# Start-up order, placement of the down-weight ternarisation, and a dedicated path for the last token tile

A Trainium2 kernel in raw Bass, reviewed for correctness before it was run.

## The reference

~~~python
import numpy as np
import jax
import jax.numpy as jnp
def _softmax(x, axis=-1):
    return jax.nn.softmax(x, axis=axis)
def _gelu(x):
    return jax.nn.gelu(x, approximate=True)
def _silu(x):
    return jax.nn.silu(x)
def _sigmoid(x):
    return jax.nn.sigmoid(x)
def _layernorm(x, axis=-1, eps=1e-05):
    m = jnp.mean(x, axis=axis, keepdims=True)
    v = jnp.var(x, axis=axis, keepdims=True)
    return (x - m) / jnp.sqrt(v + eps)
def _scatter_add(tgt, idx, src, axis=0):
    return tgt.at[idx].add(src)
def _segment_sum(src, seg, n):
    return jax.ops.segment_sum(src, seg, n)
kernel_name = 'mk_cond_seq_d1_seqx_r4_0b3fc7'
def setup_inputs(seed: int=0):
    np.random.seed(seed)
    _w = jnp.asarray
    def _rec_inputs():
        import jax
        import jax.numpy as jnp
        _rk = jax.random.key(seed)
        x = -0.0003929 + 0.9999 * jax.random.normal(jax.random.fold_in(_rk, 1), (128, 64, 256), jnp.float32)
        _lenS = 64 - jax.random.randint(jax.random.fold_in(_rk, 7), (128,), 0, max(1, 64 // 4) + 1, jnp.int32)
        _lenS2 = 64 - jax.random.randint(jax.random.fold_in(_rk, 8), (128,), 0, max(1, 64 // 4) + 1, jnp.int32)
        cond_256 = -0.0209273 + 1.04763 * jax.random.normal(jax.random.fold_in(_rk, 11), (128, 64), jnp.float32)
        return (x, cond_256)
    x, cond_256 = _rec_inputs()
    def _L0_cond_setup():
        import jax, jax.numpy as jnp
        import numpy as np
        EPS = 1e-06
        def act_quant(x):
            scale = 127.0 / jnp.clip(jnp.max(jnp.abs(x), axis=-1, keepdims=True), 1e-05, None)
            return jnp.clip(jnp.round(x * scale), -128.0, 127.0) / scale
        def weight_quant(w):
            scale = 1.0 / jnp.clip(jnp.mean(jnp.abs(w)), 1e-05, None)
            return jnp.clip(jnp.round(w * scale), -1.0, 1.0) / scale
        key = jax.random.key(seed)
        k0, k1, k2, k3, k4 = jax.random.split(key, 5)
        B, S, D, FF, C = (4, 1024, 256, 1024, 64)
        return {'x': jax.random.normal(k0, (B, S, D), jnp.float32), 'cond': jax.random.normal(k1, (B, C), jnp.float32), 'norm_w': jax.random.normal(k2, (D, C), jnp.float32) * 0.02, 'up_w': jax.random.normal(k3, (2 * FF, D), jnp.float32) * 0.02, 'down_w': jax.random.normal(k4, (D, FF), jnp.float32) * 0.02}
    _L0_cond_all = _L0_cond_setup()
    _L0_cond_in = {k: v for k, v in _L0_cond_all.items() if k in ('norm_w', 'up_w', 'down_w')}
    del _L0_cond_all
    return {'x': x, 'cond_256': cond_256, 'L0_cond_norm_w': _L0_cond_in['norm_w'], 'L0_cond_up_w': _L0_cond_in['up_w'], 'L0_cond_down_w': _L0_cond_in['down_w']}
def reference(x, cond_256, L0_cond_norm_w, L0_cond_up_w, L0_cond_down_w):
    import jax
    import jax.numpy as jnp
    def _L0_cond_ref(x, cond, norm_w, up_w, down_w):
        import jax, jax.numpy as jnp
        import numpy as np
        EPS = 1e-06
        def act_quant(x):
            scale = 127.0 / jnp.clip(jnp.max(jnp.abs(x), axis=-1, keepdims=True), 1e-05, None)
            return jnp.clip(jnp.round(x * scale), -128.0, 127.0) / scale
        def weight_quant(w):
            scale = 1.0 / jnp.clip(jnp.mean(jnp.abs(w)), 1e-05, None)
            return jnp.clip(jnp.round(w * scale), -1.0, 1.0) / scale
        scale = cond @ norm_w.T + 1.0
        ms = jnp.mean(x * x, axis=-1, keepdims=True)
        h = x * (scale[:, None, :] * jax.lax.rsqrt(ms + EPS))
        u = h @ up_w.T
        val, gate = jnp.split(u, 2, axis=-1)
        h = val * jax.nn.gelu(gate, approximate=False)
        hq = h + jax.lax.stop_gradient(act_quant(h) - h)
        wq = down_w + jax.lax.stop_gradient(weight_quant(down_w) - down_w)
        y = hq @ wq.T
        return y + x
    x = _L0_cond_ref(x, cond_256, L0_cond_norm_w, L0_cond_up_w, L0_cond_down_w)
    return x
_drawn_inputs = setup_inputs
def setup_inputs(seed=0):
    import zlib
    import numpy as np
    out = dict(_drawn_inputs(seed))
    spreads = {}
    factors = {'cond_256': 8.0, 'L0_cond_norm_w': 8.0}
    for name, (base, spread) in spreads.items():
        noise = np.random.default_rng([zlib.crc32(name.encode()), seed]).standard_normal(out[name].shape)
        drawn = base * np.exp(spread * noise) if base else spread * noise
        out[name] = jnp.asarray(drawn.astype(out[name].dtype))
    for name, factor in factors.items():
        out[name] = (out[name] * factor).astype(out[name].dtype)
    return out
~~~

## The kernel before

This version passed the check below.

~~~python
import concourse.bass as bass
from concourse import mybir
from contextlib import ExitStack
UNROLL = 4
class Tile:
    def __init__(self, place, turn=0):
        self.place, self.turn = place, turn
        self.t = UNROLL * turn + place
        self.par = place % 2
        self.slot = place % UNROLL
        self.loads = turn + place // UNROLL + 1
    def before(self, n):
        return Tile(self.place - n, self.turn)
    def after(self, n):
        return Tile(self.place + n, self.turn)
    def has_before(self, n):
        return not isinstance(self.turn, int) or self.t >= n
def cond_bitlinear_ffn(nc: bass.Bass, x, condT, norm_wT, up_w, down_wT, out):
    fp32, fp16, bf16 = mybir.dt.float32, mybir.dt.float16, mybir.dt.bfloat16
    int16, int32 = mybir.dt.int16, mybir.dt.int32
    ALU, ACT, AX = mybir.AluOpType, mybir.ActivationFunctionType, mybir.AxisListType
    P = 128
    B, S, D = x.shape
    C = condT.shape[0]
    FF = up_w.shape[0] // 2
    KD = D // P
    NF = FF // P
    TOK = 512
    NG = TOK // P
    NT = B * S // TOK
    BT = TOK // S
    SP_B = P // BT
    VAL, GATE = 0, 1
    HALF = NG // 2
    PAIRS = NF // 2
    PARTS = [(0, 2), (2, 4), (4, 6), (6, 8)]
    EPS = 1e-6
    QMIN = 1e-5
    TINY = 1e-30
    W_TOP, H_TOP = 2.0 ** 14, 2.0 ** 10
    EXP_BITS = 0x7F800000
    x_tiles = x.rearrange("b s d -> (b s) d").rearrange("(t p n) d -> t p (n d)", p=P, n=NG)
    out_tiles = out.rearrange("b s d -> (b s) d").rearrange("(t p n) d -> t p (n d)", p=P, n=NG)
    ctx = ExitStack()
    with ctx:
        def sb(name, shape, dt):
            return ctx.enter_context(nc.sbuf_tensor(name, shape, dt))
        def pb(name, shape, dt=fp32):
            return ctx.enter_context(nc.psum_tensor(name, shape, dt))
        def sem(name):
            return ctx.enter_context(nc.semaphore(name))
        ident = sb("ident", [P, P], fp32)
        ones = sb("ones", [P, P], fp32)
        half_neg = sb("half_neg", [P, NG], fp32)
        eps = sb("eps", [P, NG], fp32)
        cond_sb = sb("cond_sb", [C, B], fp32)
        norm_sb = sb("norm_sb", [C, D], fp32)
        scaleT = sb("scaleT", [P, KD, B], fp32)
        smax = sb("smax", [P, 1], fp32)
        stop = sb("stop", [1, 4], fp32)
        spow = sb("spow", [P, 1], fp32)
        srec = sb("srec", [P, 1], fp32)
        w_nat = sb("w_nat", [P, NF, 2, D], fp32)
        wmax = sb("wmax", [P, NF, 2], fp32)
        wpow = sb("wpow", [P, NF, 2], fp32)
        wrec = sb("wrec", [P, NF, 2], fp32)
        comp = sb("comp", [P, NF, 2], fp32)
        w_hi = sb("w_hi", [P, NF, 2, KD, P], fp16)
        w_lo = sb("w_lo", [P, NF, 2, KD, P], fp16)
        table = sb("table", [P, 1], fp32)
        dw = sb("dw", [P, NF, D], fp32)
        dw_abs = sb("dw_abs", [P, NF, D], bf16)
        dw_int = sb("dw_int", [P, NF, D], int16)
        dw_q = sb("dw_q", [P, NF, D], bf16)
        dsum = sb("dsum", [P, 1], fp32)
        dmean = sb("dmean", [P, 1], fp32)
        drec = sb("drec", [P, 1], fp32)
        dmean127 = sb("dmean127", [P, 1], fp32)
        x_sb = sb("x_sb", [P, UNROLL, NG * D], fp32)
        squares_out = sb("squares_out", [P, NG, D], fp32)
        msq = sb("msq", [P, NG], fp32)
        msq_eps = sb("msq_eps", [P, NG], fp32)
        rms = sb("rms", [P, NG], fp32)
        xr = sb("xr", [P, NG, D], fp32)
        hT = sb("hT", [P, KD, TOK], fp32)
        h_hi = sb("h_hi", [P, 2, KD, TOK], fp16)
        h_lo = sb("h_lo", [P, 2, KD, TOK], fp16)
        gel = sb("gel", [P, 2, TOK], fp32)
        act_h = sb("act_h", [P, 2, NF, TOK], fp32)
        amax = sb("amax", [P, 2, TOK], fp32)
        amax_part = sb("amax_part", [P, len(PARTS), TOK], fp32)
        tmax = sb("tmax", [P, NG], fp32)
        tclip = sb("tclip", [P, NG], fp32)
        trec = sb("trec", [P, NG], fp32)
        qscale = sb("qscale", [P, NG], fp32)
        deq = sb("deq", [P, 2, NG], fp32)
        q_int = sb("q_int", [P, NF, TOK], int16)
        q_bf = sb("q_bf", [P, NF, TOK], bf16)
        y_sc = sb("y_sc", [P, 2, HALF * D], fp32)
        y_out = sb("y_out", [P, 2, NG * D], fp32)
        ps_gate = [pb(f"ps_gate{i}", [P, TOK]) for i in range(2)]
        ps_val = [pb(f"ps_val{i}", [P, TOK]) for i in range(2)]
        ps_xT = pb("ps_xT", [P, TOK])
        ps_mT = pb("ps_mT", [P, TOK])
        ps_sc = pb("ps_sc", [P, TOK])
        ps_y = pb("ps_y", [P, HALF * D])
        cond_loaded = sem("cond_loaded")
        w_loaded = [sem(f"w_loaded{c}") for c in range(NF)]
        dw_loaded = sem("dw_loaded")
        x_loaded = [sem(f"x_loaded{i}") for i in range(UNROLL)]
        y_stored = [sem(f"y_stored{i}") for i in range(2)]
        const_ready = sem("const_ready")
        rms_step = sem("rms_step")
        rms_ready = sem("rms_ready")
        hi_ready = sem("hi_ready")
        lo_ready = sem("lo_ready")
        y_summed = sem("y_summed")
        setup_step = sem("setup_step")
        wrec_ready = sem("wrec_ready")
        wsplit_ready = sem("wsplit_ready")
        smax_ready = sem("smax_ready")
        spow_ready = sem("spow_ready")
        comp_ready = sem("comp_ready")
        dsum_ready = sem("dsum_ready")
        dw_ready = sem("dw_ready")
        hT_ready = sem("hT_ready")
        h_ready = sem("h_ready")
        amax_ready = sem("amax_ready")
        part_ready = sem("part_ready")
        tmax_ready = sem("tmax_ready")
        tscale_step = sem("tscale_step")
        qscale_ready = sem("qscale_ready")
        qint_ready = sem("qint_ready")
        drec_ready = sem("drec_ready")
        table_ready = sem("table_ready")
        dwint_ready = sem("dwint_ready")
        wscaled_ready = sem("wscaled_ready")
        whi_ready = sem("whi_ready")
        msq_ready = sem("msq_ready")
        xr_ready = sem("xr_ready")
        gelu_ready = sem("gelu_ready")
        q_ready = sem("q_ready")
        y_scaled = sem("y_scaled")
        wT_ready = sem("wT_ready")
        scale_ready = sem("scale_ready")
        smaxT_ready = sem("smaxT_ready")
        spowB_ready = sem("spowB_ready")
        dtotal_ready = sem("dtotal_ready")
        xT_ready = sem("xT_ready")
        gate_ready = sem("gate_ready")
        val_ready = sem("val_ready")
        amaxT_ready = sem("amaxT_ready")
        qscaleB_ready = sem("qscaleB_ready")
        y_ready = sem("y_ready")
        W_BANKS = [ps_mT, ps_sc, ps_y]
        X0_BANKS = [ps_xT, ps_gate[1]]
        W_AHEAD = 2
        W_GROUPS = [(0, 1), (1, 2), (2, 4), (4, 6), (6, 8)]
        GROUPS_FIRST = 3
        TURNS = (NT - 4) // UNROLL
        assert (NT - 4) % UNROLL == 0 and TURNS >= 1
        block = ctx.enter_context(nc.Block())
        @block.sync
        def _(sp):
            sp.dma_start(x_sb[:, 0, :], x_tiles[0, :, :]).then_inc(x_loaded[0], 16)
            sp.dma_start(cond_sb[:, :], condT).then_inc(cond_loaded, 16)
            sp.dma_start(norm_sb[:, :], norm_wT).then_inc(cond_loaded, 16)
            w_chunks = up_w.rearrange("(s c p) d -> c p s d", s=2, p=P)
            for c in range(NF):
                sp.dma_start(w_nat[:, c, :, :], w_chunks[c, :, :, :]).then_inc(w_loaded[c], 16)
            sp.dma_start(x_sb[:, 1, :], x_tiles[1, :, :]).then_inc(x_loaded[1], 16)
            sp.dma_start(dw[:, :, :], down_wT.rearrange("(f p) d -> p f d", p=P)).then_inc(dw_loaded, 16)
            for t in range(2, UNROLL):
                sp.dma_start(x_sb[:, t, :], x_tiles[t, :, :]).then_inc(x_loaded[t], 16)
            def store_and_load(tile, load=True):
                sp.wait_ge(y_summed, 2 * tile.t + 2)
                sp.dma_start(out_tiles[bass.ds(tile.t, 1), :, :].rearrange("t p m -> p t m"),
                             y_out[:, tile.par:tile.par + 1, :]).then_inc(y_stored[tile.par], 16)
                if load:
                    sp.dma_start(x_sb[:, tile.slot:tile.slot + 1, :],
                                 x_tiles[bass.ds(tile.t + UNROLL, 1), :, :].rearrange("t p m -> p t m"))\
                        .then_inc(x_loaded[tile.slot], 16)
            with sp.Fori(0, NT // UNROLL - 1) as turn:
                for place in range(UNROLL):
                    store_and_load(Tile(place, turn))
            for t in range(NT - UNROLL, NT):
                store_and_load(Tile(t), load=False)
            for par in range(2):
                sp.wait_ge(y_stored[par], 16 * (NT // 2))
        @block.gpsimd
        def _(pool):
            nc.gpsimd.memset(ones[:, :], 1.0).then_inc(const_ready, 1)
            nc.gpsimd.memset(half_neg[:, :], -0.5).then_inc(const_ready, 1)
            nc.gpsimd.memset(eps[:, :], EPS).then_inc(const_ready, 1)
            nc.gpsimd.memset(ident[:, :], 0.0).then_inc(const_ready, 1)
            pool.wait_ge(const_ready, 4)
            nc.gpsimd.affine_select(out=ident[:, :], in_=ident[:, :], compare_op=ALU.not_equal, fill=1.0,
                                    base=0, pattern=[[-1, P]], channel_multiplier=1).then_inc(const_ready, 1)
            def rms_prep(tile):
                pool.wait_ge(msq_ready, tile.t + 1)
                nc.gpsimd.tensor_tensor(msq_eps[:, :], msq[:, :], eps[:, :], ALU.add).then_inc(rms_step, 1)
                pool.wait_ge(rms_step, tile.t + 1)
                nc.gpsimd.tensor_tensor(rms[:, :], msq_eps[:, :], half_neg[:, :], ALU.pow).then_inc(rms_ready, 1)
            def w_scale(c):
                group = [g for g, (lo, hi) in enumerate(W_GROUPS) if lo <= c < hi][0]
                pool.wait_ge(wrec_ready, group + 1)
                nc.gpsimd.tensor_tensor(w_nat[:, c, :, :], w_nat[:, c, :, :],
                                        wrec[:, c, :].unsqueeze(2).broadcast_to([P, 2, D]), ALU.mult)\
                    .then_inc(wscaled_ready, 1)
            def low_part(tile, k):
                if k == 0 and tile.has_before(2):
                    pool.wait_ge(val_ready, NF * (tile.t - 1))
                pool.wait_ge(hi_ready, KD * tile.t + k + 1)
                nc.gpsimd.tensor_tensor(h_lo[:, tile.par, k, :], hT[:, k, :], h_hi[:, tile.par, k, :],
                                        ALU.subtract).then_inc(lo_ready, 1)
            def sum_y(tile, half):
                if half == 0 and tile.has_before(2):
                    pool.wait_ge(y_stored[tile.par], 8 * (tile.t - tile.par))
                pool.wait_ge(y_scaled, 2 * tile.t + half + 1)
                cols = slice(half * HALF * D, (half + 1) * HALF * D)
                nc.gpsimd.tensor_tensor(y_out[:, tile.par, cols], y_sc[:, half, :], x_sb[:, tile.slot, cols],
                                        ALU.add).then_inc(y_summed, 1)
            def step(tile, post=True, prep=True, old=True):
                if prep:
                    rms_prep(tile.after(1))
                if old:
                    sum_y(tile.before(2), 1)
                if prep:
                    for k in range(KD):
                        low_part(tile.after(1), k)
                if post:
                    sum_y(tile.before(1), 0)
            w_scale(0)
            rms_prep(Tile(0))
            w_scale(1)
            w_scale(2)
            for k in range(KD):
                low_part(Tile(0), k)
            w_scale(3)
            rms_prep(Tile(1))
            for c in range(4, NF):
                w_scale(c)
            for k in range(KD):
                low_part(Tile(1), k)
            pool.wait_ge(dwint_ready, 1)
            nc.gpsimd.tensor_scalar(dw_q[:, :, :], dw_int[:, :, :], 1.0, -1.0, ALU.min, ALU.max).then_inc(dw_ready, 1)
            step(Tile(1), old=False)
            with pool.Fori(0, TURNS) as turn:
                for j in range(UNROLL):
                    step(Tile(2 + j, turn))
            step(Tile(NT - 2))
            step(Tile(NT - 1), prep=False)
            step(Tile(NT), prep=False)
            step(Tile(NT + 1), prep=False, post=False)
        @block.scalar
        def _(act):
            def squares(tile):
                if tile.has_before(1):
                    act.wait_ge(rms_ready, tile.t)
                act.wait_ge(x_loaded[tile.slot], 16 * tile.loads)
                for n in range(NG):
                    ins = nc.scalar.activation(squares_out[:, n, :], x_sb[:, tile.slot, n * D:(n + 1) * D], ACT.Square,
                                               scale=D ** -0.5, accum_out=msq[:, n:n + 1])
                ins.then_inc(msq_ready, 1)
            def scale_x(tile):
                if tile.has_before(1):
                    act.wait_ge(xT_ready, KD * tile.t)
                act.wait_ge(rms_ready, tile.t + 1)
                for n in range(NG):
                    ins = nc.scalar.activation(xr[:, n, :], x_sb[:, tile.slot, n * D:(n + 1) * D],
                                               ACT.Copy, scale=rms[:, n:n + 1])
                ins.then_inc(xr_ready, 1)
            def high_part(tile, k):
                if k == 0 and tile.has_before(2):
                    act.wait_ge(val_ready, NF * (tile.t - 1))
                    act.wait_ge(lo_ready, KD * (tile.t - 1))
                act.wait_ge(hT_ready, KD * tile.t + k + 1)
                nc.scalar.copy(h_hi[:, tile.par, k, :], hT[:, k, :]).then_inc(hi_ready, 1)
            def w_high(c):
                act.wait_ge(wT_ready, c + 1)
                nc.scalar.copy(w_hi[:, c, :, :, :].rearrange("p s k f -> p (s k f)"), W_BANKS[c % 3][:, :])\
                    .then_inc(whi_ready, 1)
            def gelu(tile, c):
                n = NF * tile.t + c
                if tile.has_before(1) or c >= 2:
                    act.wait_ge(h_ready, n - 1)
                act.wait_ge(gate_ready, n + 1)
                nc.scalar.activation(gel[:, c % 2, :], ps_gate[c % 2][:, :], ACT.Gelu,
                                     scale=comp[:, c, GATE:GATE + 1]).then_inc(gelu_ready, 1)
            def cast_q(tile, j):
                if tile.has_before(1):
                    act.wait_ge(y_ready, 2 * tile.t)
                act.wait_ge(qint_ready, PAIRS * tile.t + j + 1)
                nc.scalar.copy(q_bf[:, 2 * j:2 * j + 2, :], q_int[:, 2 * j:2 * j + 2, :]).then_inc(q_ready, 1)
            def scale_y(tile, half):
                if tile.has_before(1):
                    act.wait_ge(y_summed, 2 * tile.t + half - 1)
                act.wait_ge(y_ready, 2 * tile.t + half + 1)
                for g in range(HALF):
                    n = half * HALF + g
                    ins = nc.scalar.activation(y_sc[:, half, g * D:(g + 1) * D], ps_y[:, g * D:(g + 1) * D],
                                               ACT.Copy, scale=deq[:, tile.par, n:n + 1])
                ins.then_inc(y_scaled, 1)
            def step(tile, up=True, post=True, prep=True, old=True, first=False, second=False):
                for c in range(NF):
                    if c == 0 and old:
                        scale_y(tile.before(2), 1)
                    if c == NF - 1 and post:
                        scale_y(tile.before(1), 0)
                    if up:
                        gelu(tile, c)
                    if c == 0 and prep:
                        squares(tile.after(1))
                    if c == 1 and prep:
                        scale_x(tile.after(1))
                    if post:
                        for j in {2: [0], 3: [1, 2], 5: [3]}.get(c, []):
                            cast_q(tile.before(1), j)
                    if first and c + W_AHEAD < NF:
                        w_high(c + W_AHEAD)
                    if first and c == NF - 2:
                        act.wait_ge(dw_loaded, 16)
                        nc.scalar.activation(dw_abs[:, :, :], dw[:, :, :], ACT.Abs, accum_out=dsum[:, :])\
                            .then_inc(dsum_ready, 1)
                    if second and c == 0:
                        act.wait_ge(drec_ready, 1)
                        nc.scalar.activation(dw_int[:, :, :], dw[:, :, :], ACT.Copy, scale=drec[:, 0:1])\
                            .then_inc(dwint_ready, 1)
                    if c in (4, 6) and prep:
                        high_part(tile.after(1), (c - 4) // 2)
            act.wait_ge(const_ready, 2)
            nc.scalar.activation(table[:, :], half_neg[:, 0:1], ACT.Gelu).then_inc(table_ready, 1)
            squares(Tile(0))
            w_high(0)
            scale_x(Tile(0))
            w_high(1)
            for k in range(KD):
                high_part(Tile(0), k)
            act.wait_ge(comp_ready, len(W_GROUPS))
            step(Tile(0), post=False, old=False, first=True)
            step(Tile(1), old=False, second=True)
            with act.Fori(0, TURNS) as turn:
                for j in range(UNROLL):
                    step(Tile(2 + j, turn))
            step(Tile(NT - 2))
            step(Tile(NT - 1), prep=False)
            step(Tile(NT), up=False, prep=False)
            scale_y(Tile(NT - 1), 1)
        @block.vector
        def _(dve):
            count = [0]
            def chain(ins):
                count[0] += 1
                ins.then_inc(setup_step, 1)
                dve.wait_ge(setup_step, count[0])
            def scale_power(dst, src, top):
                chain(nc.vector.tensor_scalar(dst, src, TINY, 1.0 / top, ALU.max, ALU.mult))
                chain(nc.vector.tensor_scalar(dst.bitcast(int32), dst.bitcast(int32), EXP_BITS, None,
                                              ALU.bitwise_and))
            def w_scales(g):
                lo, hi = W_GROUPS[g]
                for c in range(lo, hi):
                    dve.wait_ge(w_loaded[c], 16)
                    ins = nc.vector.tensor_reduce(wmax[:, c, :], w_nat[:, c, :, :], AX.X, ALU.max,
                                                  apply_absolute_value=True)
                chain(ins)
                scale_power(wpow[:, lo:hi, :], wmax[:, lo:hi, :], W_TOP)
                nc.vector.reciprocal(wrec[:, lo:hi, :], wpow[:, lo:hi, :]).then_inc(wrec_ready, 1)
            def compensation(g):
                lo, hi = W_GROUPS[g]
                nc.vector.tensor_scalar(comp[:, lo:hi, :], wpow[:, lo:hi, :], spow[:, 0:1], None, ALU.mult)\
                    .then_inc(comp_ready, 1)
            def w_low(c):
                dve.wait_ge(whi_ready, c + 1)
                nc.vector.tensor_tensor(w_lo[:, c, :, :, :].rearrange("p s k f -> p (s k f)"), W_BANKS[c % 3][:, :],
                                        w_hi[:, c, :, :, :].rearrange("p s k f -> p (s k f)"), ALU.subtract)\
                    .then_inc(wsplit_ready, 1)
            def cond_scale():
                dve.wait_ge(scale_ready, 1)
                chain(nc.vector.tensor_scalar(scaleT[:, :, :], ps_xT[:, 0:KD * B].rearrange("p (k b) -> p k b", k=KD),
                                              1.0, None, ALU.add))
                nc.vector.tensor_reduce(smax[:, :], scaleT[:, :, :], AX.XY, ALU.max,
                                        apply_absolute_value=True).then_inc(smax_ready, 1)
            def cond_power():
                dve.wait_ge(smaxT_ready, 1)
                chain(nc.vector.tensor_reduce(stop[:, 0:1], ps_val[0][0:1, 0:P], AX.X, ALU.max))
                chain(nc.vector.tensor_scalar(stop[:, 1:2], stop[:, 0:1], TINY, 1.0 / H_TOP, ALU.max, ALU.mult))
                nc.vector.tensor_scalar(stop[:, 2:3].bitcast(int32), stop[:, 1:2].bitcast(int32), EXP_BITS, None,
                                        ALU.bitwise_and).then_inc(spow_ready, 1)
            def cond_apply():
                dve.wait_ge(spowB_ready, 1)
                chain(nc.vector.tensor_copy(spow[:, :], ps_val[1][:, 0:1]))
                chain(nc.vector.reciprocal(srec[:, :], spow[:, :]))
                chain(nc.vector.tensor_scalar(scaleT[:, :, :], scaleT[:, :, :], srec[:, 0:1], None, ALU.mult))
            def down_weight_mean():
                dve.wait_ge(dtotal_ready, 1)
                chain(nc.vector.tensor_scalar(dmean[:, :], ps_sc[:, 0:1], 1.0 / (D * FF), QMIN, ALU.mult, ALU.max))
                nc.vector.reciprocal(drec[:, :], dmean[:, :]).then_inc(drec_ready, 1)
                chain(nc.vector.tensor_scalar(dmean127[:, :], dmean[:, :], 1.0 / 127.0, None, ALU.mult))
            def scale_hT(tile, k):
                if tile.has_before(1):
                    dve.wait_ge(lo_ready, KD * (tile.t - 1) + k + 1)
                dve.wait_ge(xT_ready, KD * tile.t + k + 1)
                bank = X0_BANKS[k] if not tile.has_before(1) else ps_xT
                s = scaleT[:, k, bass.ds(BT * tile.t, BT)]
                s = s.unsqueeze(1).unsqueeze(3).broadcast_to([P, NG, BT, SP_B])
                nc.vector.tensor_tensor(hT[:, k, :].rearrange("p (n b s) -> p n b s", n=NG, b=BT),
                                        bank[:, :].rearrange("p (n b s) -> p n b s", n=NG, b=BT),
                                        s, ALU.mult).then_inc(hT_ready, 1)
            def combine(tile, c):
                n = NF * tile.t + c
                dve.wait_ge(gelu_ready, n + 1)
                dve.wait_ge(val_ready, n + 1)
                nc.vector.scalar_tensor_tensor(act_h[:, tile.par, c, :], ps_val[c % 2][:, :], comp[:, c, VAL:VAL + 1],
                                               gel[:, c % 2, :], ALU.mult, ALU.mult).then_inc(h_ready, 1)
            def part_max(tile, i):
                lo, hi = PARTS[i]
                dve.wait_ge(h_ready, NF * tile.t + hi)
                nc.vector.tensor_reduce(amax_part[:, i, :], act_h[:, tile.par, lo:hi, :].rearrange("p c t -> p t c"),
                                        AX.X, ALU.max, apply_absolute_value=True).then_inc(part_ready, 1)
                if i > 0:
                    so_far = amax_part[:, 0, :] if i == 1 else amax[:, tile.par, :]
                    if i > 1:
                        dve.wait_ge(amax_ready, (len(PARTS) - 1) * tile.t + i - 1)
                    dve.wait_ge(part_ready, len(PARTS) * tile.t + i + 1)
                    nc.vector.tensor_tensor(amax[:, tile.par, :], so_far, amax_part[:, i, :], ALU.max)\
                        .then_inc(amax_ready, 1)
            def token_scales(tile):
                dve.wait_ge(amaxT_ready, tile.t + 1)
                nc.vector.tensor_reduce(tmax[:, :], ps_mT[:, :].rearrange("p (n f) -> p n f", n=NG), AX.X,
                                        ALU.max).then_inc(tmax_ready, 1)
                dve.wait_ge(tmax_ready, tile.t + 1)
                nc.vector.tensor_scalar(tclip[:, :], tmax[:, :], QMIN, None, ALU.max).then_inc(tscale_step, 1)
                dve.wait_ge(tscale_step, 2 * tile.t + 1)
                nc.vector.reciprocal(trec[:, :], tclip[:, :]).then_inc(tscale_step, 1)
                nc.vector.tensor_scalar(deq[:, tile.par, :], tclip[:, :], dmean127[:, 0:1], None, ALU.mult)
                dve.wait_ge(tscale_step, 2 * tile.t + 2)
                nc.vector.tensor_scalar(qscale[:, :], trec[:, :], 127.0, None, ALU.mult).then_inc(qscale_ready, 1)
            def quantise(tile, j):
                if tile.has_before(1):
                    dve.wait_ge(q_ready, PAIRS * (tile.t - 1) + j + 1)
                dve.wait_ge(qscaleB_ready, tile.t + 1)
                nc.vector.tensor_tensor(q_int[:, 2 * j:2 * j + 2, :], act_h[:, tile.par, 2 * j:2 * j + 2, :],
                                        ps_sc[:, :].unsqueeze(1).broadcast_to([P, 2, TOK]), ALU.mult)\
                    .then_inc(qint_ready, 1)
            def step(tile, up=True, post=True, prep=True, first=False):
                for c in range(NF):
                    if up:
                        combine(tile, c)
                    if first and c + W_AHEAD < NF:
                        w_low(c + W_AHEAD)
                    if c == 0 and post:
                        token_scales(tile.before(1))
                    if post:
                        for j in {1: [0], 2: [1, 2], 4: [3]}.get(c, []):
                            quantise(tile.before(1), j)
                    if c in (3, 5) and prep:
                        scale_hT(tile.after(1), (c - 3) // 2)
                    if c % 2 == 1 and up:
                        part_max(tile, c // 2)
            w_scales(0)
            cond_scale()
            w_scales(1)
            cond_power()
            w_scales(2)
            cond_apply()
            w_low(0)
            for k in range(KD):
                scale_hT(Tile(0), k)
            w_low(1)
            for g in range(GROUPS_FIRST, len(W_GROUPS)):
                w_scales(g)
            for g in range(len(W_GROUPS)):
                compensation(g)
            dve.wait_ge(comp_ready, len(W_GROUPS))
            step(Tile(0), post=False, first=True)
            down_weight_mean()
            step(Tile(1))
            with dve.Fori(0, TURNS) as turn:
                for j in range(UNROLL):
                    step(Tile(2 + j, turn))
            step(Tile(NT - 2))
            step(Tile(NT - 1), prep=False)
            step(Tile(NT), up=False, prep=False)
        @block.tensor
        def _(pe):
            def transpose_x(tile, k):
                if k == 0:
                    pe.wait_ge(xr_ready, tile.t + 1)
                if tile.has_before(1):
                    pe.wait_ge(hT_ready, KD * tile.t + k)
                bank = ps_xT if tile.has_before(1) else X0_BANKS[k]
                for n in range(NG):
                    ins = nc.tensor.transpose(bank[:, n * P:(n + 1) * P], xr[:, n, k * P:(k + 1) * P], ident[:, :])
                ins.then_inc(xT_ready, 1)
            def transpose_w(c):
                pe.wait_ge(wscaled_ready, c + 1)
                if c >= 3:
                    pe.wait_ge(wsplit_ready, c - 2)
                for s in (VAL, GATE):
                    for k in range(KD):
                        col = (s * KD + k) * P
                        ins = nc.tensor.transpose(W_BANKS[c % 3][:, col:col + P], w_nat[:, c, s, k * P:(k + 1) * P],
                                                  ident[:, :])
                ins.then_inc(wT_ready, 1)
            def project(bank, tile, c, s, first):
                for k in range(KD):
                    if first:
                        pe.wait_ge(hi_ready, KD * tile.t + k + 1)
                    nc.tensor.matmul(bank, w_hi[:, c, s, k, :], h_hi[:, tile.par, k, :], start=(k == 0), stop=False)
                    nc.tensor.matmul(bank, w_lo[:, c, s, k, :], h_hi[:, tile.par, k, :], start=False, stop=False)
                for k in range(KD):
                    if first:
                        pe.wait_ge(lo_ready, KD * tile.t + k + 1)
                    ins = nc.tensor.matmul(bank, w_hi[:, c, s, k, :], h_lo[:, tile.par, k, :], start=False,
                                           stop=(k == KD - 1))
                return ins
            def up_chunk(tile, c):
                n = NF * tile.t + c
                later = tile.has_before(1) or c >= 2
                if later:
                    pe.wait_ge(gelu_ready, n - 1)
                project(ps_gate[c % 2][:, :], tile, c, GATE, c == 0).then_inc(gate_ready, 1)
                if later:
                    pe.wait_ge(h_ready, n - 1)
                project(ps_val[c % 2][:, :], tile, c, VAL, False).then_inc(val_ready, 1)
            def transpose_amax(tile):
                pe.wait_ge(amax_ready, (len(PARTS) - 1) * (tile.t + 1))
                if tile.has_before(1):
                    pe.wait_ge(tmax_ready, tile.t)
                for n in range(NG):
                    ins = nc.tensor.transpose(ps_mT[:, n * P:(n + 1) * P], amax[:, tile.par, n * P:(n + 1) * P],
                                              ident[:, :])
                ins.then_inc(amaxT_ready, 1)
            def spread_qscale(tile):
                pe.wait_ge(qscale_ready, tile.t + 1)
                if tile.has_before(1):
                    pe.wait_ge(qint_ready, PAIRS * tile.t)
                for n in range(NG):
                    ins = nc.tensor.transpose(ps_sc[:, n * P:(n + 1) * P], qscale[:, n:n + 1].broadcast_to([P, P]),
                                              ident[:, :])
                ins.then_inc(qscaleB_ready, 1)
            def down(tile, half):
                if half == 0 and not tile.has_before(1):
                    pe.wait_ge(dw_ready, 1)
                if half == 0:
                    pe.wait_ge(q_ready, PAIRS * (tile.t + 1))
                if half == 1 or tile.has_before(1):
                    pe.wait_ge(y_scaled, 2 * tile.t + half)
                for g in range(HALF):
                    n = half * HALF + g
                    for f in range(NF):
                        ins = nc.tensor.matmul(ps_y[:, g * D:(g + 1) * D], q_bf[:, f, n * P:(n + 1) * P],
                                               dw_q[:, f, :], start=(f == 0), stop=(f == NF - 1))
                ins.then_inc(y_ready, 1)
            def step(tile, up=True, post=True, prep=True, first=False):
                for c in range(NF):
                    if first:
                        pe.wait_ge(wsplit_ready, c + 1)
                    if up:
                        up_chunk(tile, c)
                    if first and c + W_AHEAD < NF:
                        transpose_w(c + W_AHEAD)
                    if c == 0 and post:
                        transpose_amax(tile.before(1))
                    if c == 1 and post:
                        spread_qscale(tile.before(1))
                    if c == 2 and prep:
                        transpose_x(tile.after(1), 0)
                    if c == 4 and prep:
                        transpose_x(tile.after(1), 1)
                    if c >= NF - 2 and post:
                        down(tile.before(1), c - (NF - 2))
            pe.wait_ge(const_ready, 5)
            pe.wait_ge(cond_loaded, 32)
            for k in range(KD):
                ins = nc.tensor.matmul(ps_xT[:, k * B:(k + 1) * B], norm_sb[:, k * P:(k + 1) * P], cond_sb[:, :],
                                       start=True, stop=True)
            ins.then_inc(scale_ready, 1)
            pe.wait_ge(smax_ready, 1)
            nc.tensor.transpose(ps_val[0][0:1, 0:P], smax[:, :], ident[:, :]).then_inc(smaxT_ready, 1)
            transpose_w(0)
            pe.wait_ge(spow_ready, 1)
            nc.tensor.matmul(ps_val[1][:, 0:1], ones[0:1, :], stop[:, 2:3], start=True, stop=True)\
                .then_inc(spowB_ready, 1)
            for k in range(KD):
                transpose_x(Tile(0), k)
            transpose_w(1)
            step(Tile(0), post=False, first=True)
            pe.wait_ge(dsum_ready, 1)
            nc.tensor.matmul(ps_sc[:, 0:1], ones[:, :], dsum[:, :], start=True, stop=True).then_inc(dtotal_ready, 1)
            step(Tile(1))
            with pe.Fori(0, TURNS) as turn:
                for j in range(UNROLL):
                    step(Tile(2 + j, turn))
            step(Tile(NT - 2))
            step(Tile(NT - 1), prep=False)
            step(Tile(NT), up=False, prep=False)
def kernel(x, cond_256, L0_cond_norm_w, L0_cond_up_w, L0_cond_down_w):
    import numpy as _np
    import concourse.bacc as _bacc
    from concourse import mybir as _mybir
    from concourse.bass_utils import run_bass_kernel_spmd as _run
    nc = _bacc.Bacc("TRN2", target_bir_lowering=False, num_devices=1)
    laid_out = {
        "x": _np.ascontiguousarray(x),
        "condT": _np.ascontiguousarray(_np.asarray(cond_256).T),
        "norm_wT": _np.ascontiguousarray(_np.asarray(L0_cond_norm_w).T),
        "up_w": _np.ascontiguousarray(L0_cond_up_w),
        "down_wT": _np.ascontiguousarray(_np.asarray(L0_cond_down_w).T),
    }
    args = [nc.dram_tensor(name, a.shape, _mybir.dt.from_np(a.dtype), kind="ExternalInput").ap()
            for name, a in laid_out.items()]
    out = nc.dram_tensor("out", laid_out["x"].shape, _mybir.dt.float32, kind="ExternalOutput").ap()
    cond_bitlinear_ffn(nc, *args, out)
    r = _run(nc, [laid_out], core_ids=[0])
    return r.results[0]["out"]
~~~

## The change

The change shortens the two ends of the pipeline. At the start, the conditioning inputs load first, the conditioning scale and the first tile's normalisation run ahead of the weight splits, and the clamp of the down weights moves from Pool to Vector. At the end, the last tile no longer goes through the `ps_y`, `scale_y`, `sum_y` chain. PE accumulates its four token groups in the four idle gate and value banks as each quantised pair arrives, and Vector fuses dequantisation with the residual add so that each half is stored as soon as it is ready.

~~~diff
--- before.py
+++ after.py
@@ -131,8 +131,9 @@
         tscale_step = sem("tscale_step")
         qscale_ready = sem("qscale_ready")
         qint_ready = sem("qint_ready")
         drec_ready = sem("drec_ready")
+        y_last_summed = sem("y_last_summed")
         table_ready = sem("table_ready")
         dwint_ready = sem("dwint_ready")
         wscaled_ready = sem("wscaled_ready")
         whi_ready = sem("whi_ready")
@@ -151,21 +152,23 @@
         val_ready = sem("val_ready")
         amaxT_ready = sem("amaxT_ready")
         qscaleB_ready = sem("qscaleB_ready")
         y_ready = sem("y_ready")
+        y_last_ready = sem("y_last_ready")
         W_BANKS = [ps_mT, ps_sc, ps_y]
         X0_BANKS = [ps_xT, ps_gate[1]]
+        LAST_BANKS = ps_gate + ps_val
         W_AHEAD = 2
         W_GROUPS = [(0, 1), (1, 2), (2, 4), (4, 6), (6, 8)]
         GROUPS_FIRST = 3
         TURNS = (NT - 4) // UNROLL
         assert (NT - 4) % UNROLL == 0 and TURNS >= 1
         block = ctx.enter_context(nc.Block())
         @block.sync
         def _(sp):
-            sp.dma_start(x_sb[:, 0, :], x_tiles[0, :, :]).then_inc(x_loaded[0], 16)
             sp.dma_start(cond_sb[:, :], condT).then_inc(cond_loaded, 16)
             sp.dma_start(norm_sb[:, :], norm_wT).then_inc(cond_loaded, 16)
+            sp.dma_start(x_sb[:, 0, :], x_tiles[0, :, :]).then_inc(x_loaded[0], 16)
             w_chunks = up_w.rearrange("(s c p) d -> c p s d", s=2, p=P)
             for c in range(NF):
                 sp.dma_start(w_nat[:, c, :, :], w_chunks[c, :, :, :]).then_inc(w_loaded[c], 16)
             sp.dma_start(x_sb[:, 1, :], x_tiles[1, :, :]).then_inc(x_loaded[1], 16)
@@ -182,12 +185,17 @@
                         .then_inc(x_loaded[tile.slot], 16)
             with sp.Fori(0, NT // UNROLL - 1) as turn:
                 for place in range(UNROLL):
                     store_and_load(Tile(place, turn))
-            for t in range(NT - UNROLL, NT):
+            for t in range(NT - UNROLL, NT - 1):
                 store_and_load(Tile(t), load=False)
-            for par in range(2):
-                sp.wait_ge(y_stored[par], 16 * (NT // 2))
+            last = Tile(NT - 1)
+            for half in range(2):
+                cols = slice(half * HALF * D, (half + 1) * HALF * D)
+                sp.wait_ge(y_last_summed, (half + 1) * HALF)
+                sp.dma_start(out_tiles[last.t, :, cols], y_out[:, last.par, cols]).then_inc(y_stored[last.par], 16)
+            sp.wait_ge(y_stored[0], 16 * (NT // 2))
+            sp.wait_ge(y_stored[1], 16 * (NT // 2 + 1))
         @block.gpsimd
         def _(pool):
             nc.gpsimd.memset(ones[:, :], 1.0).then_inc(const_ready, 1)
             nc.gpsimd.memset(half_neg[:, :], -0.5).then_inc(const_ready, 1)
@@ -229,10 +237,10 @@
                     for k in range(KD):
                         low_part(tile.after(1), k)
                 if post:
                     sum_y(tile.before(1), 0)
+            rms_prep(Tile(0))
             w_scale(0)
-            rms_prep(Tile(0))
             w_scale(1)
             w_scale(2)
             for k in range(KD):
                 low_part(Tile(0), k)
@@ -241,18 +249,15 @@
             for c in range(4, NF):
                 w_scale(c)
             for k in range(KD):
                 low_part(Tile(1), k)
-            pool.wait_ge(dwint_ready, 1)
-            nc.gpsimd.tensor_scalar(dw_q[:, :, :], dw_int[:, :, :], 1.0, -1.0, ALU.min, ALU.max).then_inc(dw_ready, 1)
             step(Tile(1), old=False)
             with pool.Fori(0, TURNS) as turn:
                 for j in range(UNROLL):
                     step(Tile(2 + j, turn))
             step(Tile(NT - 2))
             step(Tile(NT - 1), prep=False)
-            step(Tile(NT), prep=False)
-            step(Tile(NT + 1), prep=False, post=False)
+            sum_y(Tile(NT - 2), 1)
         @block.scalar
         def _(act):
             def squares(tile):
                 if tile.has_before(1):
@@ -330,23 +335,24 @@
                         high_part(tile.after(1), (c - 4) // 2)
             act.wait_ge(const_ready, 2)
             nc.scalar.activation(table[:, :], half_neg[:, 0:1], ACT.Gelu).then_inc(table_ready, 1)
             squares(Tile(0))
+            scale_x(Tile(0))
             w_high(0)
-            scale_x(Tile(0))
-            w_high(1)
             for k in range(KD):
                 high_part(Tile(0), k)
+            w_high(1)
             act.wait_ge(comp_ready, len(W_GROUPS))
             step(Tile(0), post=False, old=False, first=True)
             step(Tile(1), old=False, second=True)
             with act.Fori(0, TURNS) as turn:
                 for j in range(UNROLL):
                     step(Tile(2 + j, turn))
             step(Tile(NT - 2))
             step(Tile(NT - 1), prep=False)
-            step(Tile(NT), up=False, prep=False)
-            scale_y(Tile(NT - 1), 1)
+            scale_y(Tile(NT - 2), 1)
+            for j in range(PAIRS):
+                cast_q(Tile(NT - 1), j)
         @block.vector
         def _(dve):
             count = [0]
             def chain(ins):
@@ -396,8 +402,12 @@
                 dve.wait_ge(dtotal_ready, 1)
                 chain(nc.vector.tensor_scalar(dmean[:, :], ps_sc[:, 0:1], 1.0 / (D * FF), QMIN, ALU.mult, ALU.max))
                 nc.vector.reciprocal(drec[:, :], dmean[:, :]).then_inc(drec_ready, 1)
                 chain(nc.vector.tensor_scalar(dmean127[:, :], dmean[:, :], 1.0 / 127.0, None, ALU.mult))
+            def ternary_down_weights():
+                dve.wait_ge(dwint_ready, 1)
+                nc.vector.tensor_scalar(dw_q[:, :, :], dw_int[:, :, :], 1.0, -1.0, ALU.min, ALU.max)\
+                    .then_inc(dw_ready, 1)
             def scale_hT(tile, k):
                 if tile.has_before(1):
                     dve.wait_ge(lo_ready, KD * (tile.t - 1) + k + 1)
                 dve.wait_ge(xT_ready, KD * tile.t + k + 1)
@@ -442,9 +452,9 @@
                 dve.wait_ge(qscaleB_ready, tile.t + 1)
                 nc.vector.tensor_tensor(q_int[:, 2 * j:2 * j + 2, :], act_h[:, tile.par, 2 * j:2 * j + 2, :],
                                         ps_sc[:, :].unsqueeze(1).broadcast_to([P, 2, TOK]), ALU.mult)\
                     .then_inc(qint_ready, 1)
-            def step(tile, up=True, post=True, prep=True, first=False):
+            def step(tile, up=True, post=True, prep=True, first=False, second=False):
                 for c in range(NF):
                     if up:
                         combine(tile, c)
                     if first and c + W_AHEAD < NF:
@@ -453,36 +463,48 @@
                         token_scales(tile.before(1))
                     if post:
                         for j in {1: [0], 2: [1, 2], 4: [3]}.get(c, []):
                             quantise(tile.before(1), j)
+                    if second and c == 4:
+                        ternary_down_weights()
                     if c in (3, 5) and prep:
                         scale_hT(tile.after(1), (c - 3) // 2)
                     if c % 2 == 1 and up:
                         part_max(tile, c // 2)
+            cond_scale()
             w_scales(0)
-            cond_scale()
+            cond_power()
             w_scales(1)
-            cond_power()
-            w_scales(2)
             cond_apply()
             w_low(0)
             for k in range(KD):
                 scale_hT(Tile(0), k)
+            w_scales(2)
             w_low(1)
             for g in range(GROUPS_FIRST, len(W_GROUPS)):
                 w_scales(g)
             for g in range(len(W_GROUPS)):
                 compensation(g)
             dve.wait_ge(comp_ready, len(W_GROUPS))
             step(Tile(0), post=False, first=True)
             down_weight_mean()
-            step(Tile(1))
+            step(Tile(1), second=True)
             with dve.Fori(0, TURNS) as turn:
                 for j in range(UNROLL):
                     step(Tile(2 + j, turn))
             step(Tile(NT - 2))
             step(Tile(NT - 1), prep=False)
-            step(Tile(NT), up=False, prep=False)
+            last = Tile(NT - 1)
+            token_scales(last)
+            for j in range(PAIRS):
+                quantise(last, j)
+            dve.wait_ge(y_stored[last.par], 8 * (last.t - last.par))
+            for n in range(NG):
+                dve.wait_ge(y_last_ready, n + 1)
+                cols = slice(n * D, (n + 1) * D)
+                nc.vector.scalar_tensor_tensor(y_out[:, last.par, cols], LAST_BANKS[n][:, 0:D],
+                                               deq[:, last.par, n:n + 1], x_sb[:, last.slot, cols],
+                                               ALU.mult, ALU.add).then_inc(y_last_summed, 1)
         @block.tensor
         def _(pe):
             def transpose_x(tile, k):
                 if k == 0:
@@ -578,12 +600,12 @@
                                        start=True, stop=True)
             ins.then_inc(scale_ready, 1)
             pe.wait_ge(smax_ready, 1)
             nc.tensor.transpose(ps_val[0][0:1, 0:P], smax[:, :], ident[:, :]).then_inc(smaxT_ready, 1)
-            transpose_w(0)
             pe.wait_ge(spow_ready, 1)
             nc.tensor.matmul(ps_val[1][:, 0:1], ones[0:1, :], stop[:, 2:3], start=True, stop=True)\
                 .then_inc(spowB_ready, 1)
+            transpose_w(0)
             for k in range(KD):
                 transpose_x(Tile(0), k)
             transpose_w(1)
             step(Tile(0), post=False, first=True)
@@ -594,9 +616,21 @@
                 for j in range(UNROLL):
                     step(Tile(2 + j, turn))
             step(Tile(NT - 2))
             step(Tile(NT - 1), prep=False)
-            step(Tile(NT), up=False, prep=False)
+            last = Tile(NT - 1)
+            transpose_amax(last)
+            spread_qscale(last)
+            pe.wait_ge(gelu_ready, NF * NT)
+            pe.wait_ge(h_ready, NF * NT)
+            for j in range(PAIRS):
+                pe.wait_ge(q_ready, PAIRS * last.t + j + 1)
+                for n in range(NG):
+                    for f in range(2 * j, 2 * j + 2):
+                        ins = nc.tensor.matmul(LAST_BANKS[n][:, 0:D], q_bf[:, f, n * P:(n + 1) * P], dw_q[:, f, :],
+                                               start=(f == 0), stop=(f == NF - 1))
+                    if j == PAIRS - 1:
+                        ins.then_inc(y_last_ready, 1)
 def kernel(x, cond_256, L0_cond_norm_w, L0_cond_up_w, L0_cond_down_w):
     import numpy as _np
     import concourse.bacc as _bacc
     from concourse import mybir as _mybir
~~~

## The check

The check is the build for the chip, then a run in the instruction-level simulator with its race detector on. The run must end, and the outputs must be finite and agree with the reference within bounds. The ways it can end:

A. it passes
B. a data race: two accesses to the same memory (SBUF, PSUM or DRAM) that nothing orders, a PSUM bank conflict among them
C. a semaphore race: a wait that different increments can meet, or an increment or clear that is not ordered with a wait and can change what the wait sees
D. deadlock or hang: instructions wait on each other for ever, whether the build finds the cycle, the simulator stops, or the run times out
E. NaN or inf turns up in an output or on the way
F. wrong values: finite, but they differ from the reference by more than the check allows
G. a read of memory that was never written or still holds another tile's data, or an access out of bounds
H. the build refuses the kernel: no space, an operand or instruction that the hardware rules do not allow, or a check of the builder such as low-precision accumulation
I. the chip stops the program with an error

## The review, before the run

Constants: NT=16, NF=8, NG=4, PAIRS=4, HALF=2, KD=2, TURNS=3. The last tile has t=15, par=1, slot=3.

**Tail banks (highest risk).** `LAST_BANKS` reuses `ps_gate` and `ps_val`.
- The last readers are ACT's `gelu(15,7)` and DVE's `combine(15,7)`. PE waits `gelu_ready` and `h_ready` at `NF * NT` = 128, which is each semaphore's exact total.
- Each group n has a bank to itself. A `start=(f == 0)` therefore clears only its own bits, although four groups are open at once.
- DVE reads bank n after `y_last_ready` n+1, which is attached to that bank's f=7 matmul. PE is then writing other banks only.

**q_bf and q_int.**
- `cast_q(15,j)` waits `y_ready` 30. `down(14,1)` makes the 30th increment, so the old `q_bf` is finished with.
- PE waits `q_ready` 60+j+1 and reads only f=2j and 2j+1.
- `quantise(15,j)` waits `q_ready` 56+j+1, which `cast_q(14,j)` supplies.

**deq.** The write has no semaphore of its own, and DVE now reads it on the same engine.
- The later `qscale` instruction increments `qscale_ready`. PE waits on that and raises `qscaleB_ready`, and `quantise(15)` waits on that before the fused adds. ACT already relied on the same chain.
- The old reader of par 1, `scale_y(13,1)`, precedes `gelu(15,0)` on ACT.

**y_out and stores.**
- Tiles 1, 3, …, 13 make seven stores, 112 increments. DVE waits 8*(15-1)=112, so every earlier store of par 1 has landed.
- Later increments of `y_stored[1]` come only from the two half stores, which wait `y_last_summed` 2 and 4.
- Final waits are 128 for par 0 (eight stores) and 16*9=144 for par 1 (seven plus two). Both match the full totals.
- The half being stored and the half being written are disjoint columns.

**x_sb slot 3.** DVE never waits `x_loaded[3]` itself. ACT's `squares(15)` does, and `gelu_ready` carries the order to DVE. Nothing reloads the slot.

**Remaining tail counts.**
- Pool's `sum_y` now covers tiles 0 to 14, giving `y_summed` 30. Tile 14's store waits 30.
- `scale_y(14,1)` needs `y_summed` 28 and `y_ready` 30, and both arrive.
- `transpose_amax(15)` needs `amax_ready` 48 and `tmax_ready` 15. `spread_qscale(15)` needs `qint_ready` 60. No cycle appears.

**Start-up cycles.**
- PE now waits `spow_ready` before `transpose_w(0)`. DVE reaches `cond_power` after only `cond_scale` and `w_scales(0)`, neither of which needs a weight transpose.
- Pool runs `rms_prep(Tile(0))` first, which needs only ACT's `squares(0)`.
- DVE's `w_low(0)` needs `w_high(0)`, which follows `scale_x(0)` and `transpose_w(0)`. Both are reachable.
- `w_scales(2)` is now after `scale_hT(0)`. Pool's `w_scale(2)` and `low_part(0)` wait for it, and nothing DVE needs earlier depends on them.
- `w_high(1)` follows `high_part(0)`. `hT_ready` 2 comes before DVE blocks in `w_low(1)`.

**Start-up banks.**
- `ps_xT` is overwritten by `transpose_x(0,0)` after `spow_ready`, hence after `cond_scale` read it.
- `ps_val[1]` is read in `cond_apply`, before `w_low(0)`. PE waits `wsplit_ready` before any value chunk.
- `ps_gate[1]` is read by `scale_hT(0,1)` before `w_low(1)`, and chunk 1 waits `wsplit_ready` 2.

**dw_q on DVE.** ACT writes `dw_int` at c=0 of tile 1 and DVE waits `dwint_ready` at c=4. PE first needs `dw_ready` at c=6. DVE needs nothing from PE's c=6 to get there. Removing the Pool wait loses no order that another access used.

**Operands and numerics.** The fused op has one PSUM tensor, an SBUF tensor and a `[P,1]` scalar, the same form as `combine`. It computes `ps*deq + x`, as before. The output is 256 fp32 columns, within one bank. The clamp is the same min and max on int16 into bf16.

The least trusted place is the unsignalled `deq` write read back by its own engine. The trip through PE closes it.

A 93%, B 2.5%, C 1%, D 1%, E 0.3%, F 0.7%, G 0.5%, H 0.7%, I 0.3%.
Forecast: A.

## The result

The version passed the check.

## Which parts matter

Each of these was run through the same check:

- the change without its part at lines 186 to 246 (from `for t in range(NT - UNROLL, NT):`) of the kernel before: failed with a data race ("RaceCondition: Single-core race (core 0) / READ(dw_q) without proper synchronization with prior op WRITE(dw_q) which is DVE instruction #85, but this READ is only synchronized with DVE instructions through #84. / Prior Instruction I-1249 : DVE TensorScalarPtr wait:S[dwint_ready]>=1 out=[dt.bfloat16@dw_q_set:[[2048, 128], [1, 2048]]] in=[dt.int16@dw_int_set:[[2048, 128], [1, 2048]], 1, -1] op0=AluOpType.min reverse0=False op1=AluOpType.max reverse1=False apply_transpose=False is_tensor_scalar_addr=False is_scalar_tensor_tensor=False is_tensor_tensor_scan=")
- the change without its part at lines 484 to 598 (from `step(Tile(NT), up=False, prep=False)`) of the kernel before: deadlocked ("DeadlockException: Deadlock detected! / simulate(): machine quiescent with 37 timeline(s) still parked — deadlock: /   core 0 I-157: parked on SemWait { wait: SyncWait { sync_type: semaphore, id: 139, ant_name: Some("y_last_summed"), wait_mode: sem_ge_imm, wait_value: Some(2), wait_reg: None }, receive_overhead_ns: 0 }")

## Why

**The down weights have one writer and one increment.** PE's first `down` waits `pe.wait_ge(dw_ready, 1)`. In the passing version the only increment comes from `ternary_down_weights()`, whose clamp writes all of `dw_q`. DVE runs it at chunk 4 of `step(Tile(1), second=True)`, and PE first needs it at chunk 6 of its own `step(Tile(1))`.

The first run with a part left out shows how little would break this. It restored Pool's clamp, which also ends in `.then_inc(dw_ready, 1)`, and kept DVE's. With two writers, a wait for 1 does not show that both writes are done. The detector reported `READ(dw_q) without proper synchronization` against DVE instruction #85, with the read synchronised only through #84. That run also restored the old SP tail, which by count would wait for `y_summed` 32 where Pool now supplies 30. The run reported the race and not this, so the second fault is a reading, not run.

**The tail signal has a producer.** SP, after storing tiles 12 to 14, waits `sp.wait_ge(y_last_summed, (half + 1) * HALF)`, that is 2 and then 4. The supplier is DVE's loop after `step(Tile(NT - 1), prep=False)`, with one increment per group and four in all. The second run left out both the DVE and the PE tail. SP still waited, no line incremented the semaphore, and the run ended with SP parked on `y_last_summed` at `wait_value: Some(2)`. That is a missing producer rather than a cycle.

**Four groups are open at once.** The new PE loop has `j` outside `n`, so all four token groups are half summed between pairs. The PSUM page says that a starting matmul clears the written-bits of its whole bank in the quadrants it writes. `LAST_BANKS = ps_gate + ps_val` gives each group its own bank, so `start=(f == 0)` touches only its own sum. Putting two of these groups in the halves of `ps_y` under this loop order would lose partial sums; `down` could share that bank because it finishes one group before the next. This slip was not run.

**The banks are free.** `transpose_amax(last)` waits `amax_ready` 48. The 48th increment is raised in `part_max(15, 3)`, which waits `h_ready` 128, and `combine(15, 7)` before it waits `gelu_ready` 128. The explicit waits for `NF * NT` state the same order directly. DVE then reads bank n only after `y_last_ready` n+1, which sits on that bank's last matmul.

**`y_out` and its stores.** Tiles 1, 3, …, 13 give 7 × 16 = 112 on `y_stored[1]`, which is DVE's wait `8 * (last.t - last.par)`. The two half stores bring it to 144, SP's final `16 * (NT // 2 + 1)`. Keeping 128 there could have let SP finish before both half stores had landed (not run).

**`deq` is read on its own engine.** The later `qscale` instruction raises `qscale_ready`, PE answers with `qscaleB_ready`, and `quantise(last, j)` waits for that before the fused adds.

**What the evidence does not settle.** Each run undid several edits together: the first also restored Pool's start-up order, the second also moved `transpose_w(0)` back. Neither isolates the start-up reordering, the bank choice, the `y_stored` counts or the `deq` path. Those rest on the full pass and on reading.

## On a chip

The pass does not show the values a chip would give at the rounding step: the ScalarE page says that activation functions are table fits made to an error budget, and nothing shown says whether the simulator models them, so a quantised value near a rounding boundary could differ. A PSUM collision would raise an error on a chip according to the PSUM page, but the waits in the code keep PE and DVE in different banks at any one time in the tail. No timing is shown, so any gain in speed is open.

## The review in hindsight

The forecast was right. The deciding step was counting every tail semaphore over all 16 tiles: `y_summed` 30, `y_stored[1]` 112 and 144, `y_last_summed` 2 and 4. Pairing these with "Each group n has a bank to itself" closed the four open sums.

One place was thinner than it should have been. On `dw_q` it said "Removing the Pool wait loses no order that another access used", but never stated that `dw_ready` is left with a single increment. The first run with a part left out shows that this is what PE's wait for 1 depends on.

It was right to name the `gelu_ready` and `h_ready` waits for 128 as the guard on the reused banks. `transpose_amax(last)` had already waited `amax_ready` 48, which implies both, so the two waits repeat an order that already held.

## What to carry to other kernels

When work moves from one engine to another, check that the old producer and its increment are gone: a wait for 1 with two writers can leave one write unordered, as the first run shows. When a tail gets its own path, match every new wait with a line that still raises it, since a wait that no line raises hangs, as the second run shows. When a reduction loop is turned inside out so that several accumulation groups stay open, give each group its own PSUM bank or separate quadrants, because a starting matmul clears the written-bits of the whole bank in the quadrants it writes.
